# Gated cross-attention followed by a routed expert feed-forward layer

A Trainium2 kernel in raw Bass, and a series of changes to it. Each change is traced through the code, then its result is given.

For each batch the kernel runs 64 score tiles through a pipeline whose stages lag one another by a fixed number of steps. The tensor engine writes scores into `sc_bank`, the vector engine masks them into `prob` with a row extreme in `negmax`, and the scalar or GpSimd engine shifts them. The tensor engine then transposes the tile into `tr_bank`, the scalar engine's Exp moves it to `pt`, and `weigh` accumulates into `pv_bank`. Projections, normalisation and routing are slotted between the steps and take turns on the two `sp_bank` banks, counted by `s_m` and `s_md`. Every hand-over is a semaphore count, and after the last batch's tiles the banks are used again for the experts' hidden layers.

## The inputs

The reference program's inputs, by name, type and shape:

~~~text
x: float32 [4, 512, 256]
ctx_1024: float32 [4, 512, 256]
mask_Bx1xSxS2_ik1: int32 [4, 1, 512, 512]
g_xattn: float32 [1]
g_ffn: float32 [1]
L0_xattn_adj: float32 [512, 512]
L0_xattn_Wq: float32 [256, 256]
L0_xattn_bq: float32 [256]
L0_xattn_Wk: float32 [256, 256]
L0_xattn_bk: float32 [256]
L0_xattn_Wv: float32 [256, 256]
L0_xattn_bv: float32 [256]
L0_xattn_Wo: float32 [256, 256]
L0_xattn_bo: float32 [256]
L0_ffn_gate_w: float32 [8, 256]
L0_ffn_w1: float32 [8, 256, 1024]
L0_ffn_b1: float32 [8, 1024]
L0_ffn_w2: float32 [8, 1024, 256]
L0_ffn_b2: float32 [8, 256]
~~~

## The kernel

This version passes the check below. Parts that the changes do not touch are left out, as marked.

~~~python
from contextlib import ExitStack
import concourse.bass as bass
from concourse import mybir
ALU = mybir.AluOpType
ACT = mybir.ActivationFunctionType
AX = mybir.AxisListType
F32 = mybir.dt.float32
BF16 = mybir.dt.bfloat16
I32 = mybir.dt.int32
ds = bass.ds
P = 128
EPS = 1e-5
SHUT = 1e28
BIG = 3e38
K_PARTS = (3, 3, 2)
PAIRS = sum(K_PARTS)
def build(nc, x, ctx_in, mask, g_xattn, g_ffn, adj, Wq, bq, Wk, bk, Wv, bv, Wo, bo,
          gate_w, w1, b1, w2, b2, out):
    B, S, E = x.shape
    X, _, DFF = w1.shape
    D = P // PAIRS
    H = E // D
    QT = S // P
    EC = E // P
    FC = DFF // P
    TOK = B * S
    NT = TOK // P
    SLOTS = NT + X - 1
    SLOTS_R = SLOTS + SLOTS % 2
    KNOWN = TOK - TOK // B
    EARLY = -(-(KNOWN - X * (P - 1)) // P)
    LATE = SLOTS - EARLY
    LATE_R = SLOTS_R - EARLY
    EROWS = 3
    EOUT = 4
    assert LATE % 2 == 0
    HG = 4
    NG = H // HG
    QH = 2
    GROUPS = QH * NG
    QPG = QT // QH
    TPG = QPG * HG
    TILES = GROUPS * TPG
    HALF = S // QH
    VW = 32
    NQ = P // (HG * D)
    assert (D, H, E, S) == (16, 16, 256, 512)
    NB = 6
    NS = 3
    NTB = 2
    LT = 4
    LE = 4
    LP = LE + 1
    LO = LP + QT
    LAG = LO + 1
    FIRST_ACT = (5, PAIRS, 0, 0)
    ACT_SHIFTS = (3, 6)
    def act_shifts(n):
        return n // 8 * len(ACT_SHIFTS) + sum(1 for i in range(n % 8) if i in ACT_SHIFTS)
    def pool_shifts(n):
        return n - act_shifts(n)
    def before(n, bufs):
        t = n % TILES
        if t >= bufs:
            return n - bufs
        if n < TILES:
            return None
        return n - t - 1 - (TILES - 1 - t) % bufs
    PRO = ["Wq", "Wk", "small", "next x", "next x", "next ctx", "next ctx", "next q", "next k", "next q", "next k",
           "Wv", "Wo", "gate"]
    PRE = len(PRO)
    FIRST_NEXT = PRO.index("next x")
    NEXT = 8
    TAIL_A = [(15, "heads", 0), (18, "heads", 1), (23, "turn", 0), (25, "turn", 1), (29, "out", 0),
              (33, "out", 1), (38, "normed", 0), (41, "normed", 1), (43, "gate", (0, 1)), (51, "rank", 0)]
    USES = sorted([(10, "values", 0), (11, "values", 1)] + TAIL_A
# ... lines 77 to 81 left out
    LAST_USES = sorted([(10, "values", 0), (11, "values", 1), (13, "heads", 0), (14, "heads", 1), (16, "turn", 0),
# ... lines 83 to 86 left out
    NEXT_USES = [(k, w, a) for k, w, a in USES if w.startswith("next")]
    ACT_AT, VE_AT, ACT_QK_AT, VE_QK_AT = 1, 1, 2, 3
    OUT_STATS_AT = VE_AT + 1
    OUT_RSTD = ({32: 0, 36: 1, 56: 2, 59: 3}, {23: 0, 25: 1, 55: 2, 57: 3})
    ROW_STEPS = ({36: 0, 39: 1, 59: 2, 63: 3}, {25: 0, 27: 1, 57: 2, 59: 3})
    SHIFT_STEP, EXP_STEP, PICK_STEPS = (45, 33), (46, 34), ((47, 48, 49), (35, 36, 37))
    STATS_STEPS, RSTD_STEP, NORM_STEPS = (61, 62, 64, 65), 66, (67, 69, 71, 73)
    CAST_STEPS = {n + VE_QK_AT + 1: (i, w, a) for i, (n, w, a) in enumerate(USES)
                  if w in ("next q", "next k")}
    SPLIT_STEPS = {n + 1: use for n, use in CAST_STEPS.items()}
    SLOT_STEPS, SCATTERED_STEP = ((53, 55, 57, 59), (41, 43, 45, 47)), (72, 60)
    TABLE_STEPS = (41, 42, 43, 44, 45, 48, 49, 50, 51, 52, 57, 58)
    INDEX_STEP = TILES - 2
    ABS_STEPS = {29: 0, 34: 1, 40: 2, 45: 3}
    SHUT_STEPS = {31: 0, 36: 1, 44: 2, 48: 3}
    MASK_STEPS, LATE_MASK_STEPS = {42: 0, 44: 1}, {13: 2, 15: 3}
    WV_STEP, WO_STEP, GATE_STEP, FIRST_NORM_STEPS = 2, 4, 6, (2, 3, 4, 5)
    assert min(USES)[0] >= LAG and max(USES)[0] + 3 < LAG + TILES
    PER = len(USES)
    LAST_SHIFT = len(LAST_USES) - PER
    assert PER % 2 == 0 and len(NEXT_USES) == NEXT
    def at_step(uses, n):
        return [(i, w, a) for i, (k, w, a) in enumerate(uses) if k == n]
    def ready(b, i):
        return b * PER + (PRE + i + 1)
    def free(b, i):
        return b * (PER // 2) + (PRE + i) // 2
    def first_next(j):
        return FIRST_NEXT + j - PRE
    def setup_at(what):
        return PRO.index(what) - PRE
    with ExitStack() as st:
        def sb(name, shape, dt=F32):
            return st.enter_context(nc.sbuf_tensor(name, shape, dt))
        def sem(name):
            return st.enter_context(nc.semaphore(name))
# ... lines 123 to 215 left out
        bank = [st.enter_context(nc.psum_tensor(f"bank{i}", [P, 512], F32)) for i in range(8)]
        sc_bank, tr_bank, pv_bank, sp_bank = bank[0:NS], bank[NS:NS + NTB], bank[5], bank[6:8]
        x1_d = nc.dram_tensor("x1_d", [TOK + 1, E], F32, kind="Internal").ap()
        xn_d = nc.dram_tensor("xn_d", [TOK + 1, E], F32, kind="Internal").ap()
        slot_d = nc.dram_tensor("slot_d", [X * TOK + P, 2], I32, kind="Internal").ap()
# ... lines 221 to 231 left out
                "small", "gatew", "bcast", "x", "ctx", "mask", "const", "m", "stat", "mv",
                "rstd", "xn", "p0", "rest", "p1", "parts", "stack", "adjm", "penal", "v",
                "score", "xT", "masked", "shact", "shpool", "trans", "cact", "abs", "pv", "osb", "tg", "vinit")]
        s_wraw = [sem(f"wraw{w}") for w in range(4)]
        s_waited = [sem("waited0"), sem("waited1")]
        t_x, t_out = ([sem(f"{n}{k}") for k in range(2)] for n in ("t_xres", "t_out"))
        s_adj, s_perm = sem("adj"), sem("perm")
        s_first = [sem(f"first{g}") for g in range(NG)]
        r_fill, f_free = sem("r_fill"), sem("f_free")
        s_eps, t_eps, s_half = sem("eps"), sem("t_eps"), sem("half")
        s_md = [sem("md0"), sem("md1")]
        (t_rinv, t_attn, t_atT, t_x1, t_stat, t_mv, t_rstd, t_row, t_x2T, t_rowfree, r_dve, t_ones) = [
            sem("t_" + n) for n in (
# ... lines 245 to 262 left out
        def h_bank(u, c):
            return bank[1 + 2 * u + c // 4][:, (c % 4) * P:(c % 4 + 1) * P]
        def y_bank(u):
            return bank[5 + u][:, 0:E]
        def early_y_bank(s):
            return y_bank(0 if s == 1 else s % 2)
        block = st.enter_context(nc.Block())
        def wait_apart(eng, s, value):
            eng.wait_ge(s, value)
            eng.sem_inc(s_waited[eng is nc.vector], 1)
        FIRST = 16 * 2 * PAIRS
        STACKED = NQ * FIRST
        def place_of(h):
# ... lines 276 to 291 left out
        def _(sp):
# ... lines 293 to 302 left out
            sp.dma_start(maski[:], m_v[0]).then_inc(s_mask, 16)
            sp.dma_start(adjr[:], adj_v).then_inc(s_adj, 16)
            load_w(2)
            load_w(3)
            sp.dma_start(gate_r, gate_w).then_inc(s_gatew, 16)
            for dst, src in ((bvb[:], bv), (bob[:], bo)):
                sp.dma_start(dst, src.rearrange("(o e) -> o e", o=1).to_broadcast([P, E])).then_inc(s_bcast, 16)
            for n, g in enumerate((g_xattn, g_ffn)):
                sp.dma_start(gr[:, n:n + 1], g.rearrange("(o e) -> o e", o=1).to_broadcast([P, 1])).then_inc(s_bcast, 16)
            sp.wait_ge(s_xT, 2)
            sp.dma_start(xin[:], x_v[1]).then_inc(s_x, 16)
            sp.wait_ge(s_xT, 4)
            sp.dma_start(cin[:], c_v[1]).then_inc(s_ctx, 16)
            for m in range(EC):
                for g in range(NQ):
                    for t in range(2):
                        sp.wait_ge(s_parts, 2 * m + t + 1)
                        stack_in(sp, ds(0, 1), t, g, m, m + 1, range(FIRST_ACT[m * NQ + g] if t == 1 else 0, PAIRS),
                                 s_first[m * NQ + g])
            def load_xres(t, u):
                sp.dma_start(xres[:, u], xt_v[ds(t, 1)].rearrange("b p e -> p (b e)")).then_inc(t_x[u], 16)
            def rows_out(b, t, k):
                u = k % 2
                sp.wait_ge(t_row, b * 4 + k + 1)
                sp.dma_start(x1_d[ds((t + u) * P, P), :], rows[:, u, 0:E]).then_inc(t_out[u], 16)
                sp.dma_start(xn_d[ds((t + u) * P, P), :], rows[:, u, E:2 * E]).then_inc(t_out[u], 16)
            def next_xres(b, nxt, k):
                sp.wait_ge(t_x1, b * 4 + k + 1)
# ... lines 331 to 351 left out
            for b in range(B - 1):
# ... lines 353 to 363 left out
                for side in range(2):
                    sp.wait_ge(s_parts, (b + 1) * 4 + 3 + side)
                    for g in range(NQ):
                        stack_in(sp, par, side, g, 0, EC, range(PAIRS), s_stack)
# ... lines 368 to 405 left out
            def load_slots(j, v, after=None):
# ... lines 407 to 409 left out
                sp.dma_start(slots[:, ds(j + EARLY, 1), :].rearrange("p s a -> p (s a)"),
                             slot_d[ds(at, P), :]).then_inc(r_slots[v], 16)
            def load_w1(j, v, after=None):
                e = sp.value_load(eid[0:1, ds(j + EARLY, 1)], min_val=0, max_val=X - 1)
                if after is not None:
# ... lines 415 to 431 left out
        def _(po):
            po.memset(ident[:], 0.0).then_inc(s_const, 1)
            po.memset(ones[:], 1.0).then_inc(s_const, 1)
            po.memset(minus_half[:], -0.5).then_inc(s_half, 1)
            po.memset(shut[:], SHUT).then_inc(s_half, 1)
# ... lines 437 to 440 left out
            def norm(b):
                wait_apart(po, s_mv, b * QT + QT)
                po.tensor_scalar(mv[:, :, 1], mv[:, :, 1], EPS, None, ALU.add).then_inc(s_eps, 1)
                po.wait_ge(s_eps, b + 1)
                po.tensor_tensor(rstd[:], mv[:, :, 1], minus_half[:], ALU.pow).then_inc(s_rstd, 1)
# ... lines 446 to 472 left out
            po.memset(logit[:], 0.0).then_inc(t_ones, 1)
            po.memset(empty[:, :, 0], TOK).then_inc(r_init, 1)
            po.memset(empty[:, :, 1], 0).then_inc(r_init, 1)
            po.memset(zrow, 0.0).then_inc(r_init, 1)
            po.wait_ge(r_init, 3)
            po.dma_start(slot_d[0:X * TOK].rearrange("(p s) a -> p s a", p=P), empty[:]).then_inc(r_fill, 16)
            po.dma_start(slot_d[X * TOK:], empty[:, 0]).then_inc(r_fill, 16)
            for d in (x1_d, xn_d):
                po.dma_start(d[TOK:TOK + 1, :], zrow).then_inc(r_fill, 16)
            def mask(b, qt):
                wait_apart(po, s_penal, b * QT + qt + 1)
                po.tensor_tensor(adjm[:, qt], adjr[:, qt], maski[:, qt].bitcast(F32), ALU.subtract
                                 ).then_inc(s_adjm, 1)
            def cast(b, i, t, m):
                wait_apart(po, s_md[i % 2], free(b, i) + 1)
                po.tensor_copy(parts[:, t, 1, m], rest[:]).then_inc(s_p1, 1)
            def split(t, m, nxt):
                po.wait_ge(s_p1, nxt * 4 + (2 * m + t + 1))
                po.tensor_tensor(parts[:, t, 2, m], rest[:], parts[:, t, 1, m], ALU.subtract).then_inc(s_parts, 1)
            po.wait_ge(s_adj, 16)
            for qt in range(QT // 2):
                mask(0, qt)
            norm(1)
            def tail_rstd(b, k):
                u = k % 2
                wait_apart(po, t_mv, b * 4 + k + 1)
                po.tensor_scalar(mv2[:, u, 1:2], mv2[:, u, 1:2], EPS, None, ALU.add).then_inc(t_eps, 1)
                po.wait_ge(t_eps, b * 4 + k + 1)
                po.tensor_tensor(rstd2[:, u:u + 1], mv2[:, u, 1:2], minus_half[:, 0:1],
# ... lines 502 to 514 left out
            def early_index():
                wait_apart(po, e_slots, 16 * EARLY)
                po.tensor_copy(eidx[:], slots[:, 0:EARLY, 0]).then_inc(e_idx, 1)
                wait_apart(po, e_idx, 1)
            def early_normed(s):
                if s >= EROWS:
                    wait_apart(po, f_xt, s - EROWS + 1)
                po.indirect_dma_start(erow[s % EROWS][1], None, xn_d,
                                      bass.IndirectOffsetOnAxis(ap=eidx[:, s:s + 1], axis=0)
                                      ).then_inc(e_row[s % EROWS], 16)
            def early_x(s):
                if s >= EROWS:
                    wait_apart(po, f_out, s - EROWS + 1)
                po.indirect_dma_start(erow[s % EROWS][0], None, x1_d,
                                      bass.IndirectOffsetOnAxis(ap=eidx[:, s:s + 1], axis=0)
                                      ).then_inc(e_x1[s % EROWS], 16)
# ... lines 531 to 535 left out
            def step(b, n, last=False):
                if (n < TILES or not last) and n % 8 not in ACT_SHIFTS:
                    m = n % TILES % NB
                    wait_apart(po, s_masked, b * TILES + n + 1)
                    po.tensor_scalar(prob[:, m], prob[:, m], -1.0, negmax[:, m:m + 1], ALU.mult, ALU.add
                                     ).then_inc(s_shpool, 1)
                if n in OUT_RSTD[last]:
                    tail_rstd(b, OUT_RSTD[last][n])
                if n == SLOT_STEPS[last][0]:
                    pairs(b)
                if n in SLOT_STEPS[last]:
                    to_slots(SLOT_STEPS[last].index(n))
                if n == SCATTERED_STEP[last]:
                    slots_written(b)
                if n in LATE_MASK_STEPS:
                    if b > 0 and LATE_MASK_STEPS[n] == QT // 2:
                        wait_apart(po, s_masked, b * TILES)
                    mask(b, LATE_MASK_STEPS[n])
                if last:
                    if n == INDEX_STEP:
                        early_index()
                    return
                if n == RSTD_STEP and b + 2 < B:
                    norm(b + 2)
                if n in CAST_STEPS:
                    i, what, m = CAST_STEPS[n]
                    cast(b, i, int(what == "next k"), m)
                if n in SPLIT_STEPS:
                    i, what, m = SPLIT_STEPS[n]
                    split(int(what == "next k"), m, b + 1)
                if n in MASK_STEPS:
                    if MASK_STEPS[n] == 0:
                        wait_apart(po, s_masked, b * TILES + TILES // 2)
                    mask(b + 1, MASK_STEPS[n])
            po.wait_ge(r_fill, 64)
            for n in range(LAG):
                step(0, n)
            for b in range(B - 1):
                for n in range(LAG, LAG + TILES):
                    step(b, n)
            for n in range(LAG, LAG + TILES):
                step(B - 1, n, True)
            early_normed(0)
            early_normed(1)
            early_x(0)
            early_normed(2)
            early_x(1)
            early_x(2)
            for k in range(2):
                tail_rstd(B, k)
# ... lines 586 to 623 left out
            early_scatter(4)
            def hand_on(j, i, v, gi, first=False, more=True):
                if more:
                    wait_apart(po, f_xt, j + (EARLY + 1))
# ... lines 628 to 643 left out
        def _(pe):
            def bank_free(b, i):
                k = PRE + i
                if b > 0 or k >= 2:
                    pe.wait_ge(s_md[k % 2], free(b, i))
                return sp_bank[k % 2]
            pe.wait_ge(s_const, 3)
            def turn_w(w, i):
                pe.wait_ge(s_wraw[w], 16)
                o = bank_free(0, i)
                for k in range(EC):
                    for m in range(EC):
                        mm = pe.transpose(o[:, k * E + m * P:k * E + (m + 1) * P],
                                          wraw[:, w, m, k * P:(k + 1) * P], ident[:])
                mm.then_inc(s_m, 1)
            def keep_busy(n):
                for _ in range(n):
                    pe.matmul(bank[0][:, 0:2 * P], ones[:], ident[:].bitcast(BF16), start=True, stop=True)
            keep_busy(15)
            turn_w(0, setup_at("Wq"))
            keep_busy(16)
            turn_w(1, setup_at("Wk"))
            pe.wait_ge(s_small, 48)
            pe.wait_ge(s_perm, 1)
            nr, nq = X * FC, 2 * EC
            o = bank_free(0, setup_at("small"))
            pe.transpose(o[:, 0:nr], rowsm, ident[0:nr, 0:nr])
            pe.transpose(o[:, nr:nr + nq], rowsp.rearrange("c g d h -> c (g d h)"), ident[0:nq, 0:nq]).then_inc(s_m, 1)
            def turn_in(b, i, src, k):
                o = bank_free(b, i)
                for t in range(QT):
                    mm = pe.transpose(o[:, t * P:(t + 1) * P], src[:, t, k * P:(k + 1) * P], ident[:])
                mm.then_inc(s_m, 1)
            def project(b, i, w, src, m, k):
                o = bank_free(b, i) if k == 0 else sp_bank[i % 2]
                mm = pe.matmul(o[:], wT[:, w, k, m * P:(m + 1) * P], src[:, k],
                               start=k == 0, stop=k == EC - 1)
                if k == EC - 1:
                    mm.then_inc(s_m, 1)
            def next_use(b, i, what, k, nxt):
                if what == "next x":
                    if k == 0:
                        pe.wait_ge(s_xn, nxt * QT + QT)
                    turn_in(b, i, xin, k)
                if what == "next ctx":
                    if k == 0:
                        pe.wait_ge(s_ctx, nxt * 16 + 16)
                    turn_in(b, i, cin, k)
                if what == "next q":
                    if k == 0:
                        pe.wait_ge(s_xT, nxt * 4 + 2)
                    project(b, i, 0, xT, k, 0)
                if what == "next k":
                    if k == 0:
                        pe.wait_ge(s_xT, nxt * 4 + 4)
                    project(b, i, 1, cT, k, 0)
            def next_rest(b, i, what, k):
                if what == "next q":
                    project(b, i, 0, xT, k, 1)
                if what == "next k":
                    project(b, i, 1, cT, k, 1)
            def values(b, i, h):
                o = bank_free(b, i)
                for t in range(2):
                    for k in range(EC):
                        mm = pe.matmul(o[:, t * E:(t + 1) * E], cT[:, k, (2 * h + t) * P:(2 * h + t + 1) * P],
                                       wT[:, 2, k], start=k == 0, stop=k == EC - 1)
                mm.then_inc(s_m, 1)
            def tail_use(b, i, what, k):
                if what == "rank":
# ... lines 714 to 720 left out
                    for t in range(QT - 1):
                        for t2 in range(t + 1, QT):
                            mm = pe.matmul(o[:, t2 * X:(t2 + 1) * X], ones[:], onehot[:, t], start=False,
                                           stop=t == QT - 2)
                    mm.then_inc(s_m, 1)
                    return
                if what == "gate":
                    pe.wait_ge(t_x2T, b * 4 + k[-1] + 1)
                    o = bank_free(b, i)
                    for j, kk in enumerate(k):
                        for c in range(EC):
                            mm = pe.matmul(o[:, j * X:(j + 1) * X], x2T[:, kk % 2, c], gateT[:, c],
                                           start=c == 0, stop=c == EC - 1)
                    mm.then_inc(s_m, 1)
                    return
                u = k % 2
# ... lines 737 to 751 left out
                if what == "normed":
                    pe.wait_ge(t_row, b * 4 + k + 1)
                    o = bank_free(b, i)
                    for c in range(EC):
                        mm = pe.transpose(o[:, c * P:(c + 1) * P], rows[:, u, E + c * P:E + (c + 1) * P],
                                          ident[:])
                mm.then_inc(s_m, 1)
            def scores(b, par, n):
                g, qt, q2, h, j = tile_of(n)
                m = n % TILES % NS
                if before(n, NS) is not None:
                    pe.wait_ge(s_masked, b * TILES + (before(n, NS) + 1))
                q = stack[:, par, 0, place_of(h), qt * P:(qt + 1) * P].rearrange("p o q -> p (o q)")
                k = stack[:, par, 1, place_of(h), :].rearrange("p o q -> p (o q)")
                pe.matmul(sc_bank[m][:], q, k, start=True, stop=True).then_inc(s_score, 1)
            def transposes(b, n):
                if n % 8 in ACT_SHIFTS:
                    pe.wait_ge(s_shact, b * act_shifts(TILES) + act_shifts(n + 1))
                else:
                    pe.wait_ge(s_shpool, b * pool_shifts(TILES) + pool_shifts(n + 1))
                if n >= NTB:
                    pe.wait_ge(s_cact, b * TILES + (n - NTB + 1))
                for c in range(QT):
                    mm = pe.transpose(tr_bank[n % NTB][:, c * P:(c + 1) * P], prob[:, n % TILES % NB, c * P:(c + 1) * P],
                                      ident[:])
                mm.then_inc(s_trans, 1)
            def weigh(b, g, c):
                if c == 0:
                    pe.wait_ge(s_cact, b * TILES + TPG * (g + 1))
                    pe.wait_ge(s_osb, b * GROUPS + (g + 2))
                hg = g % NG
                for j in range(HG):
                    mm = pe.matmul(pv_bank[32 * j:32 * j + 32, (g % 2) * HALF:(g % 2 + 1) * HALF],
                                   vals[:, c, hg * HG + j, :], pt[:, g % 2, c, j, :],
                                   start=c == 0, stop=c == QT - 1)
                if c == QT - 1:
                    mm.then_inc(s_pv, 1)
            def step(b, n, uses, last=False):
                if n < TILES or not last:
                    if n < NG * TPG and n % TPG == 0 and b == 0:
                        pe.wait_ge(s_first[n // TPG], FIRST)
                    if n == TILES:
                        pe.wait_ge(s_stack, b * STACKED + STACKED)
                    scores(b, ds((b + n // TILES) % 2, 1), n)
                if LT <= n and (n < TILES + LT or not last):
                    transposes(b, n - LT)
                if n >= LP + TPG and (n - LP) % TPG in (0, 2):
                    g, c = divmod(n - LP - TPG, TPG)
                    if g == 0 and c == 0:
                        pe.wait_ge(s_v, b * 2 + 2)
                    weigh(b, g, c)
                    weigh(b, g, c + 1)
                for i, what, k in at_step(uses, n - 1):
                    if what.startswith("next"):
                        next_rest(b, i, what, k)
                for i, what, k in at_step(uses, n):
                    if what == "heads" and k == 2:
                        pe.wait_ge(s_osb, b * GROUPS + (NG + 2))
                    if what == "values":
                        values(b, i, k)
                    elif what.startswith("next"):
                        next_use(b, i, what, k, b + 1)
                    else:
                        tail_use(b, i, what, k)
            keep_busy(8)
            for j, (n, what, k) in enumerate(NEXT_USES):
                next_use(0, first_next(j), what, k, 0)
                next_rest(0, first_next(j), what, k)
            pe.wait_ge(s_parts, 2)
            keep_busy(46)
            pe.wait_ge(t_ones, 2)
            for n in range(LAG):
                step(0, n, USES)
                if n == WV_STEP:
                    turn_w(2, setup_at("Wv"))
                if n == WO_STEP:
                    turn_w(3, setup_at("Wo"))
                if n == GATE_STEP:
                    pe.wait_ge(s_gatew, 16)
                    o = bank_free(0, setup_at("gate"))
                    for k in range(EC):
                        mm = pe.transpose(o[:, k * X:(k + 1) * X], gate_r[:, k * P:(k + 1) * P], ident[0:X, 0:X])
                    mm.then_inc(s_m, 1)
            for b in range(B - 1):
                for n in range(LAG, LAG + TILES):
                    step(b, n, USES)
            def early_turn(s):
                pe.wait_ge(e_row[s % EROWS], 16 * (s // EROWS + 1))
                for k in range(EC):
                    mm = pe.transpose(xg_bank(s % 2)[:, k * P:(k + 1) * P],
                                      erow[s % EROWS][1][:, k * P:(k + 1) * P], ident[:])
                mm.then_inc(f_xt, 1)
            def early_hidden(s, half):
                u = s % 2
                w = s % len(ew1)
                if half == 0:
                    pe.wait_ge(e_w1[w], 16 * (s // len(ew1) + 1))
                    pe.wait_ge(f_xgT, s + 1)
                for c in range(half * FC // 2, (half + 1) * FC // 2):
                    for k in range(EC):
                        mm = pe.matmul(h_bank(u, c), ew1[w][:, k, c * P:(c + 1) * P], xgT[:, u, k],
                                       start=k == 0, stop=k == EC - 1)
                    mm.then_inc(f_h, 1)
            def early_y(s, half):
                u = s % 2
                e = pe.value_load(eid[0:1, s:s + 1], min_val=0, max_val=X - 1)
# ... lines 858 to 865 left out
                    mm.then_inc(f_y, 1)
            def last_tail(what, k=0):
                i = next(i for i, (n, w, a) in enumerate(TAIL_A) if w == what and (what == "gate" or a == k))
                tail_use(B, i + LAST_SHIFT, what, TAIL_A[i][2])
            for n in range(LAG, TILES + LT):
                step(B - 1, n, LAST_USES, True)
            for c in range(QT):
                weigh(B - 1, GROUPS - 1, c)
            pe.wait_ge(s_masked, B * TILES)
            pe.wait_ge(e_eid, 1)
            early_turn(0)
            early_hidden(0, 0)
            pe.wait_ge(s_osb, B * GROUPS + 2)
            last_tail("heads", 0)
            last_tail("heads", 1)
            early_hidden(0, 1)
            early_turn(1)
            last_tail("turn", 0)
# ... lines 884 to 941 left out
        def _(act):
            def turned_w(w, i):
                act.wait_ge(s_m, ready(0, i))
                act.activation(wT[:, w], sp_bank[i % 2][:].rearrange("p (k f) -> p k f", k=EC), ACT.Copy,
                               ).then_inc(s_md[i % 2], 1)
            def turned_heads(w, i):
                act.wait_ge(s_m, ready(0, i))
                act.activation(wT[:, w].rearrange("p k (g d h) -> p (k g) h d", g=E // (HG * D), d=D),
                               sp_bank[i % 2][:].rearrange("p (g h d) -> p g h d", h=HG, d=D), ACT.Copy,
# ... lines 951 to 953 left out
            act.activation(rowsp.rearrange("c g d h -> c g h d"), rowsq.rearrange("c (g h d) -> c g h d", h=HG, d=D),
                           ACT.Copy).then_inc(s_perm, 1)
            turned_heads(1, setup_at("Wk"))
            small = setup_at("small")
            act.wait_ge(s_m, ready(0, small))
            act.activation(colsm[:], sp_bank[small % 2][:, 0:X * FC + 2 * EC], ACT.Copy).then_inc(s_tg, 1)
            act.wait_ge(s_tg, 1)
            act.activation(bqc, bqc, ACT.Copy, scale=float(D) ** -0.5).then_inc(s_md[small % 2], 1)
            act.wait_ge(s_md[small % 2], free(0, small) + 1)
            def next_use(b, i, what, k, nxt):
                o = sp_bank[i % 2]
                act.wait_ge(s_m, ready(b, i))
                if what in ("next x", "next ctx"):
                    dst = xT if what == "next x" else cT
                    act.activation(dst[:, k], o[:], ACT.Copy).then_inc(s_xT, 1)
                    act.wait_ge(s_xT, nxt * 4 + (1 if what == "next x" else 3) + k)
                    act.sem_inc(s_md[i % 2], 1)
                else:
                    t = int(what == "next k")
                    if nxt == 1:
                        for g in range(NG):
                            act.wait_ge(s_first[g], FIRST)
                    if nxt > 1:
                        act.wait_ge(s_stack, (nxt - 1) * STACKED)
                    act.activation(parts[:, t, 0, k], o[:], ACT.Identity,
                                   bias=(bqc, bkc)[t][:, k:k + 1]).then_inc(s_p0, 1)
            def tail_use(b, i, what, k):
                if what not in ("turn", "normed"):
                    return
                act.wait_ge(s_m, ready(b, i))
                dst, done = (atT, t_atT) if what == "turn" else (x2T, t_x2T)
                act.activation(dst[:, k % 2], sp_bank[i % 2][:, 0:E].rearrange("p (k q) -> p k q", k=EC),
                               ACT.Copy).then_inc(done, 1)
                act.wait_ge(done, b * 4 + k + 1)
                act.sem_inc(s_md[i % 2], 1)
# ... lines 989 to 999 left out
            def step(b, n, uses, last=False):
                c = n - LE
                if 0 <= c and (c < TILES or not last):
                    g, qt, q2, h, j = tile_of(c)
                    act.wait_ge(s_trans, b * TILES + c + 1)
                    if c >= 2 * TPG:
                        act.wait_ge(s_pv, b * GROUPS + (c // TPG - 1))
                    act.activation(pt[:, g % 2, :, j, q2 * P:(q2 + 1) * P],
                                   tr_bank[c % NTB][:].rearrange("p (c q) -> p c q", c=QT),
                                   ACT.Exp).then_inc(s_cact, 1)
                if n >= LO + TPG and (n - LO) % TPG == 0:
                    g = (n - LO) // TPG - 1
                    act.wait_ge(s_pv, b * GROUPS + g + 1)
                    act.activation(o_sb[:, g % NG, g // NG], pv_bank[:, (g % 2) * HALF:(g % 2 + 1) * HALF],
                                   ACT.Copy).then_inc(s_osb, 1)
                if n in ABS_STEPS and not last:
                    take_abs(b + 1, ABS_STEPS[n])
                if n in SHUT_STEPS and not last:
                    shut_out(b + 1, SHUT_STEPS[n])
                for i, what, k in at_step(uses, n - ACT_AT):
                    if what in ("next x", "next ctx"):
                        next_use(b, i, what, k, b + 1)
                    elif not what.startswith("next"):
                        tail_use(b, i, what, k)
                for i, what, k in at_step(uses, n - ACT_QK_AT):
                    if what in ("next q", "next k"):
                        next_use(b, i, what, k, b + 1)
                if n == EXP_STEP[last]:
                    route_exp(b)
                if (n < TILES or not last) and n % 8 in ACT_SHIFTS:
                    m = n % TILES % NB
                    act.wait_ge(s_masked, b * TILES + n + 1)
                    act.activation(prob[:, m], prob[:, m], ACT.Identity, scale=-1.0,
                                   bias=negmax[:, m:m + 1]).then_inc(s_shact, 1)
            act.wait_ge(s_half, 2)
            for j, (n, what, k) in enumerate(NEXT_USES):
# ... lines 1036 to 1042 left out
                if (what, k) == ("next q", 1):
                    act.wait_ge(s_parts, 2)
                    stack_in(act, ds(0, 1), 1, 0, 0, 1, range(FIRST_ACT[0]), s_first[0])
            stack_in(act, ds(0, 1), 1, 1, 0, 1, range(FIRST_ACT[1]), s_first[1])
# ... lines 1047 to 1049 left out
            for n in range(LAG):
# ... lines 1051 to 1055 left out
                if n == GATE_STEP:
                    gate = setup_at("gate")
                    act.wait_ge(s_m, ready(0, gate))
                    act.activation(gateT[:].rearrange("p k x -> p (k x)"), sp_bank[gate % 2][:, 0:EC * X],
                                   ACT.Copy).then_inc(s_md[gate % 2], 1)
                    act.wait_ge(s_bcast, 64)
                    act.activation(tg[:], gr[:], ACT.Tanh).then_inc(s_tg, 1)
            for b in range(B - 1):
                for n in range(LAG, LAG + TILES):
                    step(b, n, USES)
            def turned_rows(s, u):
                act.wait_ge(f_xt, s + 1)
                act.activation(xgT[:, u], xg_bank(u).rearrange("p (k q) -> p k q", k=EC),
                               ACT.Copy).then_inc(f_xgT, 1)
            def hidden(s, u, e, half):
                act.wait_ge(f_h, s * FC + (half + 1) * (FC // 2))
                for c in range(half * FC // 2, (half + 1) * FC // 2):
                    act.activation(hT[:, u, c], h_bank(u, c), ACT.Relu, bias=b1c[:, ds(e * FC + c, 1)]
                                   ).then_inc(f_hT, 1)
            def expert_of(s):
                return act.value_load(eid[0:1, ds(s, 1)], min_val=0, max_val=X - 1)
            def last_tail(what, k):
                i = next(i for i, (n, w, a) in enumerate(TAIL_A) if w == what and a == k)
                tail_use(B, i + LAST_SHIFT, what, k)
            for n in range(LAG, TILES + LE):
                step(B - 1, n, LAST_USES, True)
            act.wait_ge(s_pv, B * GROUPS)
            act.activation(o_sb[:, (GROUPS - 1) % NG, (GROUPS - 1) // NG],
                           pv_bank[:, (GROUPS - 1) % 2 * HALF:((GROUPS - 1) % 2 + 1) * HALF], ACT.Copy).then_inc(s_osb, 1)
            turned_rows(0, 0)
            act.wait_ge(e_eid, 1)
            e = expert_of(0)
            hidden(0, 0, e, 0)
            hidden(0, 0, e, 1)
            turned_rows(1, 1)
            last_tail("turn", 0)
# ... lines 1092 to 1124 left out
        def _(ve):
            def norm_stats(b, t):
                ve.wait_ge(s_x, b * 16 + 16)
                ve.bn_stats(stats[:, t], xin[:, t]).then_inc(s_stat, 1)
                wait_apart(ve, s_stat, b * QT + t + 1)
                ve.bn_aggr(mv[:, t], stats[:, t]).then_inc(s_mv, 1)
            def norm(b, t):
                ve.wait_ge(s_rstd, b + 1)
                ve.tensor_scalar(xin[:, t], xin[:, t], mv[:, t, 0:1], rstd[:, t:t + 1],
                                 ALU.subtract, ALU.mult).then_inc(s_xn, 1)
            def next_use(b, i, what, m, nxt):
                if what not in ("next q", "next k"):
                    return
                t = int(what == "next k")
                k = 2 * m + t + 1
                ve.wait_ge(s_p0, nxt * 4 + k)
                if nxt > 0 or k > 1:
                    ve.wait_ge(s_parts, nxt * 4 + (k - 1))
                ve.scalar_tensor_tensor(out=rest[:], in0=sp_bank[i % 2][:], scalar=(bqc, bkc)[t][:, m:m + 1],
                                        in1=parts[:, t, 0, m], op0=ALU.add, op1=ALU.subtract
                                        ).then_inc(s_md[i % 2], 1)
            def values(b, i, h):
                ve.wait_ge(s_m, ready(b, i))
                for t in range(2):
                    ins = ve.tensor_tensor(vals[:, 2 * h + t, :, 0:D],
# ... lines 1150 to 1155 left out
            def tail_use(b, i, what, k):
                o = sp_bank[i % 2]
                if what == "heads":
                    u = k % 2
                    o4 = o[:].rearrange("p (h w) -> p h w", w=VW)
                    ve.wait_ge(s_m, ready(b, i))
                    ve.reciprocal(rinv[:, u], o4[:, :, D]).then_inc(t_rinv, 1)
                    ve.wait_ge(t_rinv, b * 4 + k + 1)
                    ve.tensor_tensor(attn[:, u].rearrange("p (h d) -> p h d", d=D), o4[:, :, 0:D],
                                     rinv[:, u].rearrange("p (h o) -> p h o", o=1).to_broadcast([P, H, D]),
                                     ALU.mult).then_inc(t_attn, 1)
                    ve.wait_ge(t_attn, b * 4 + k + 1)
                    ve.sem_inc(s_md[i % 2], 1)
                if what == "out":
                    u = k % 2
                    r = rows[:, u]
                    ve.wait_ge(s_m, ready(b, i))
                    ve.wait_ge(t_x[u], b * 32 + (8 * (k - u) + 16))
                    ve.wait_ge(t_rowfree, b * 4 + k + 1)
                    ve.tensor_tensor(r[:, 0:E], o[:, 0:E], bob[:], ALU.add).then_inc(s_md[i % 2], 1)
                    ve.wait_ge(s_md[i % 2], free(b, i) + 1)
                    ve.scalar_tensor_tensor(out=r[:, 0:E], in0=r[:, 0:E], scalar=tg[:, 0:1], in1=xres[:, u],
                                            op0=ALU.mult, op1=ALU.add).then_inc(t_x1, 1)
                if what == "gate":
                    ve.wait_ge(s_m, ready(b, i))
                    t = (k[0] + 2) % 4
                    ve.tensor_copy(logit[:, t:t + len(k), :].rearrange("p t x -> p (t x)"),
                                   o[:, 0:len(k) * X]).then_inc(s_md[i % 2], 1)
                if what == "rank":
                    ve.wait_ge(s_m, ready(b, i))
                    place_tokens(b, i, o)
# ... lines 1187 to 1202 left out
            ROUTE_LINKS = 9
# ... lines 1204 to 1284 left out
            def step(b, n, uses, last=False):
                if n < TILES or not last:
# ... lines 1287 to 1290 left out
                    if before(n, NB) is not None:
                        ve.wait_ge(s_trans, b * TILES + (before(n, NB) + 1))
                    wait_apart(ve, s_score, b * TILES + n + 1)
                    ve.tensor_tensor_reduce(out=prob[:, m % NB], in0=sc_bank[m % NS][:], in1=adjm[:, qt],
                                            scale=-1.0, scalar=BIG, op0=ALU.add, op1=ALU.min,
                                            accum_out=negmax[:, m % NB:m % NB + 1]).then_inc(s_masked, 1)
                for i, what, k in at_step(uses, n - VE_AT):
                    if what == "values":
# ... lines 1299 to 1352 left out
            for j, (n, what, m) in enumerate(NEXT_USES):
                i = first_next(j)
                next_use(0, i, what, m, 0)
                if what in ("next q", "next k"):
                    t = int(what == "next k")
                    ve.wait_ge(s_md[i % 2], free(0, i) + 1)
                    ve.tensor_copy(parts[:, t, 1, m], rest[:]).then_inc(s_p1, 1)
                    ve.wait_ge(s_p1, 2 * m + t + 1)
                    ve.tensor_tensor(parts[:, t, 2, m], rest[:], parts[:, t, 1, m], ALU.subtract
                                     ).then_inc(s_parts, 1)
            for t in range(QT):
                norm_stats(1, t)
            for n in range(LAG):
                step(0, n, USES)
                if n in FIRST_NORM_STEPS:
                    norm(1, FIRST_NORM_STEPS.index(n))
            ve.wait_ge(s_tg, 2)
            ve.wait_ge(s_bcast, 64)
            ve.wait_ge(s_vinit, 2)
            ve.wait_ge(s_const, 19)
            ve.wait_ge(t_ones, 2)
            ve.wait_ge(r_fill, 64)
            ve.sem_inc(t_rowfree, 2)
            ve.sem_inc(r_free, 1)
            ve.sem_inc(s_osb, 2)
            for b in range(B - 1):
                for n in range(LAG, LAG + TILES):
                    step(b, n, USES)
# ... lines 1381 to 1396 left out
            def last_tail(what, k=0):
                i = next(i for i, (n, w, a) in enumerate(TAIL_A) if w == what and (what == "gate" or a == k))
                tail_use(B, i + LAST_SHIFT, what, TAIL_A[i][2])
                return i + LAST_SHIFT
# ... lines 1401 to 1444 left out
            then(ve.scalar_tensor_tensor(out=bf_l, in0=slot_l, scalar=float(P), in1=bf_l, op0=ALU.mult, op1=ALU.add))
            ve.tensor_scalar(base_i[:, EARLY:], bf_l, least[:, 0:1], float(X * TOK), ALU.add, ALU.min).then_inc(r_eid, 1)
            for s in range(2, EARLY):
                early_out(s)
# ... lines 1449 to 1465 left out
_INS = ["x", "ctx_1024", "mask_Bx1xSxS2_ik1", "g_xattn", "g_ffn", "L0_xattn_adj", "L0_xattn_Wq",
        "L0_xattn_bq", "L0_xattn_Wk", "L0_xattn_bk", "L0_xattn_Wv", "L0_xattn_bv", "L0_xattn_Wo",
        "L0_xattn_bo", "L0_ffn_gate_w", "L0_ffn_w1", "L0_ffn_b1", "L0_ffn_w2", "L0_ffn_b2"]
def kernel(**inputs):
# ... lines 1470 to 1474 left out
    for name in _INS:
        a = np.ascontiguousarray(inputs[name])
        arrays[f"in_{name}"] = a
        args.append(nc.dram_tensor(f"in_{name}", a.shape, mybir.dt.from_np(a.dtype), kind="ExternalInput").ap())
    shape = inputs["x"].shape
    out = nc.dram_tensor("out_y", shape, F32, kind="ExternalOutput").ap()
# ... lines 1481 to 1484 left out
~~~

## The check

Each version is built for the chip and then run in the instruction-level simulator with its race detector on. The run must end, and the outputs must be finite and agree with the reference within bounds. A version can fail by a data race (a PSUM bank conflict among them), a semaphore race, a deadlock, NaN or inf, wrong values, a read of memory that it has not written, or a refusal by the build. The simulator fills memory that was never written with NaN and refuses most reads of bytes that still belong to an earlier tile.

## Change 1, to the kernel above

~~~diff
--- before.py
+++ after.py
@@ -46,8 +46,8 @@
     NQ = P // (HG * D)
     assert (D, H, E, S) == (16, 16, 256, 512)
     NB = 6
-    NS = 3
-    NTB = 2
+    NS = 2
+    NTB = 3
     LT = 4
     LE = 4
     LP = LE + 1
@@ -769,10 +769,10 @@
                     pe.wait_ge(s_shact, b * act_shifts(TILES) + act_shifts(n + 1))
                 else:
                     pe.wait_ge(s_shpool, b * pool_shifts(TILES) + pool_shifts(n + 1))
-                if n >= NTB:
-                    pe.wait_ge(s_cact, b * TILES + (n - NTB + 1))
+                if before(n, NTB) is not None:
+                    pe.wait_ge(s_cact, b * TILES + (before(n, NTB) + 1))
                 for c in range(QT):
-                    mm = pe.transpose(tr_bank[n % NTB][:, c * P:(c + 1) * P], prob[:, n % TILES % NB, c * P:(c + 1) * P],
+                    mm = pe.transpose(tr_bank[n % TILES % NTB][:, c * P:(c + 1) * P], prob[:, n % TILES % NB, c * P:(c + 1) * P],
                                       ident[:])
                 mm.then_inc(s_trans, 1)
             def weigh(b, g, c):
@@ -1005,7 +1005,7 @@
                     if c >= 2 * TPG:
                         act.wait_ge(s_pv, b * GROUPS + (c // TPG - 1))
                     act.activation(pt[:, g % 2, :, j, q2 * P:(q2 + 1) * P],
-                                   tr_bank[c % NTB][:].rearrange("p (c q) -> p c q", c=QT),
+                                   tr_bank[c % TILES % NTB][:].rearrange("p (c q) -> p c q", c=QT),
                                    ACT.Exp).then_inc(s_cact, 1)
                 if n >= LO + TPG and (n - LO) % TPG == 0:
                     g = (n - LO) // TPG - 1
~~~

The change gives the score tiles two PSUM banks and the transpose tiles three, and makes `transposes` and the Exp index `tr_bank` by tile number within a batch, with the `s_cact` wait taken from `before`. Two things are to be checked: whether each `s_cact` wait covers the last reader of its `tr_bank` across the batch wrap, and whether `early_hidden` writes `h_bank` only after those banks' earlier readers finish.

`tr_bank` is now `bank[2:5]`. `transposes` and the Exp both take the tile number modulo 64, then modulo 3, and the Exp waits `s_trans` for its own tile. Inside a batch `before(n, 3)` is n - 3, the previous tile of that bank. Tiles 64, 65 and 66 use entries 0, 1 and 2, and `before` gives 63, 61 and 62, which have the same remainders. The scalar queue is strict FIFO (the Trainium skill, "PSUM — Partial Sum Buffer"), so `s_cact` at `before` + 1 means that reader is done. Exp 63 needs the transposes of tile 63, issued at step 67, and tile 64's wait stands at step 68, so no circle arises.

`h_bank` starts at `bank[1]`, a score bank whose vector reads all precede `pe.wait_ge(s_masked, B * TILES)`. Banks 2 to 4 are read by Exps. The last group's `weigh` with `c == 0` waits `s_cact` for (B - 1) * 64 + 8 * 8 = B * 64, which is every Exp, and it stands before `early_hidden(0, 0)`. Both sets of readers have finished.

Verdict: it passes the check.

Result: the version passed the check.

## Change 2, on top of change 1

This one passes the check and is taken as given; a later change starts from it.

~~~diff
--- before.py
+++ after.py
@@ -813,25 +813,19 @@
                         next_use(b, i, what, k, b + 1)
                     else:
                         tail_use(b, i, what, k)
-            keep_busy(8)
             for j, (n, what, k) in enumerate(NEXT_USES):
                 next_use(0, first_next(j), what, k, 0)
                 next_rest(0, first_next(j), what, k)
-            pe.wait_ge(s_parts, 2)
-            keep_busy(46)
+            turn_w(2, setup_at("Wv"))
+            turn_w(3, setup_at("Wo"))
+            pe.wait_ge(s_gatew, 16)
+            o = bank_free(0, setup_at("gate"))
+            for k in range(EC):
+                mm = pe.transpose(o[:, k * X:(k + 1) * X], gate_r[:, k * P:(k + 1) * P], ident[0:X, 0:X])
+            mm.then_inc(s_m, 1)
             pe.wait_ge(t_ones, 2)
             for n in range(LAG):
                 step(0, n, USES)
-                if n == WV_STEP:
-                    turn_w(2, setup_at("Wv"))
-                if n == WO_STEP:
-                    turn_w(3, setup_at("Wo"))
-                if n == GATE_STEP:
-                    pe.wait_ge(s_gatew, 16)
-                    o = bank_free(0, setup_at("gate"))
-                    for k in range(EC):
-                        mm = pe.transpose(o[:, k * X:(k + 1) * X], gate_r[:, k * P:(k + 1) * P], ident[0:X, 0:X])
-                    mm.then_inc(s_m, 1)
             for b in range(B - 1):
                 for n in range(LAG, LAG + TILES):
                     step(b, n, USES)
~~~

## Change 3, on top of change 2

~~~diff
--- before.py
+++ after.py
@@ -46,8 +46,8 @@
     NQ = P // (HG * D)
     assert (D, H, E, S) == (16, 16, 256, 512)
     NB = 6
-    NS = 2
-    NTB = 3
+    NS = 3
+    NTB = 2
     LT = 4
     LE = 4
     LP = LE + 1
@@ -769,10 +769,10 @@
                     pe.wait_ge(s_shact, b * act_shifts(TILES) + act_shifts(n + 1))
                 else:
                     pe.wait_ge(s_shpool, b * pool_shifts(TILES) + pool_shifts(n + 1))
-                if before(n, NTB) is not None:
-                    pe.wait_ge(s_cact, b * TILES + (before(n, NTB) + 1))
+                if n >= NTB:
+                    pe.wait_ge(s_cact, b * TILES + (n - NTB + 1))
                 for c in range(QT):
-                    mm = pe.transpose(tr_bank[n % TILES % NTB][:, c * P:(c + 1) * P], prob[:, n % TILES % NB, c * P:(c + 1) * P],
+                    mm = pe.transpose(tr_bank[n % NTB][:, c * P:(c + 1) * P], prob[:, n % TILES % NB, c * P:(c + 1) * P],
                                       ident[:])
                 mm.then_inc(s_trans, 1)
             def weigh(b, g, c):
@@ -999,7 +999,7 @@
                     if c >= 2 * TPG:
                         act.wait_ge(s_pv, b * GROUPS + (c // TPG - 1))
                     act.activation(pt[:, g % 2, :, j, q2 * P:(q2 + 1) * P],
-                                   tr_bank[c % TILES % NTB][:].rearrange("p (c q) -> p c q", c=QT),
+                                   tr_bank[c % NTB][:].rearrange("p (c q) -> p c q", c=QT),
                                    ACT.Exp).then_inc(s_cact, 1)
                 if n >= LO + TPG and (n - LO) % TPG == 0:
                     g = (n - LO) // TPG - 1
~~~

The change returns to three score banks and two transpose banks, and indexes `tr_bank` by the running tile number with an `s_cact` wait for tile `n - NTB`. Two things are to be checked: whether `transposes` and the Exp name the same `tr_bank` for every tile past `TILES`, and whether the `s_masked` wait in `scores` covers the last reader of each `sc_bank` across the batch wrap.

`tr_bank` is `bank[3:5]`. `transposes` writes `tr_bank[n % NTB]` and the Exp reads `tr_bank[c % NTB]` for the same number, with `NTB` 2. Tile 64 gives entry 0 on both engines and tile 69 gives entry 1. `TILES` is even, so when the next batch's frame goes on at tile 6, entry 0 follows entry 1 and the alternation is unbroken. Tile n waits `s_cact` for `b * TILES + (n - NTB + 1)`, the Exp of tile n - 2, the last reader of that bank. The names agree and each write follows its reader.

`sc_bank` is `bank[0:3]`, and `scores` uses `n % TILES % NS`. Within a batch `before(n, 3)` is n - 3. At tile 64 it gives 63, so the wait is `s_masked` at `b * TILES` + 64. The vector engine adds one to `s_masked` per tile, in tile order, so this count covers all 64 reads of the batch. Tiles 65 and 66 follow on the same queue, their banks already free. Every score bank's last reader is covered across the wrap.

Verdict: it passes the check.

Result: the version passed the check.

## Change 4, to the kernel above

~~~diff
--- before.py
+++ after.py
@@ -96,7 +96,7 @@
     SPLIT_STEPS = {n + 1: use for n, use in CAST_STEPS.items()}
     SLOT_STEPS, SCATTERED_STEP = ((53, 55, 57, 59), (41, 43, 45, 47)), (72, 60)
     TABLE_STEPS = (41, 42, 43, 44, 45, 48, 49, 50, 51, 52, 57, 58)
-    INDEX_STEP = TILES - 2
+    INDEX_STEP, NORMED_STEPS = TILES - 5, (TILES - 5, TILES - 2)
     ABS_STEPS = {29: 0, 34: 1, 40: 2, 45: 3}
     SHUT_STEPS = {31: 0, 36: 1, 44: 2, 48: 3}
     MASK_STEPS, LATE_MASK_STEPS = {42: 0, 44: 1}, {13: 2, 15: 3}
@@ -266,7 +266,7 @@
             return bank[5 + u][:, 0:E]
         def early_y_bank(s):
             return y_bank(0 if s == 1 else s % 2)
-        block = st.enter_context(nc.Block())
+        block = st.enter_context(nc.Block(no_gpsimd_drain=True))
         def wait_apart(eng, s, value):
             eng.wait_ge(s, value)
             eng.sem_inc(s_waited[eng is nc.vector], 1)
@@ -554,6 +554,8 @@
                 if last:
                     if n == INDEX_STEP:
                         early_index()
+                    if n in NORMED_STEPS:
+                        early_normed(NORMED_STEPS.index(n))
                     return
                 if n == RSTD_STEP and b + 2 < B:
                     norm(b + 2)
@@ -575,8 +577,6 @@
                     step(b, n)
             for n in range(LAG, LAG + TILES):
                 step(B - 1, n, True)
-            early_normed(0)
-            early_normed(1)
             early_x(0)
             early_normed(2)
             early_x(1)
@@ -656,9 +656,9 @@
                         mm = pe.transpose(o[:, k * E + m * P:k * E + (m + 1) * P],
                                           wraw[:, w, m, k * P:(k + 1) * P], ident[:])
                 mm.then_inc(s_m, 1)
-            def keep_busy(n):
+            def keep_busy(n, o=bank[0]):
                 for _ in range(n):
-                    pe.matmul(bank[0][:, 0:2 * P], ones[:], ident[:].bitcast(BF16), start=True, stop=True)
+                    pe.matmul(o[:, 0:2 * P], ones[:], ident[:].bitcast(BF16), start=True, stop=True)
             keep_busy(15)
             turn_w(0, setup_at("Wq"))
             keep_busy(16)
@@ -819,9 +819,14 @@
                 next_rest(0, first_next(j), what, k)
             pe.wait_ge(s_parts, 2)
             keep_busy(46)
+            for landed in range(2 * PAIRS - 4, 2 * PAIRS):
+                pe.wait_ge(s_first[0], 16 * landed)
+                keep_busy(3)
             pe.wait_ge(t_ones, 2)
             for n in range(LAG):
                 step(0, n, USES)
+                if n < LT:
+                    keep_busy(5, pv_bank)
                 if n == WV_STEP:
                     turn_w(2, setup_at("Wv"))
                 if n == WO_STEP:
@@ -869,11 +874,11 @@
                 tail_use(B, i + LAST_SHIFT, what, TAIL_A[i][2])
             for n in range(LAG, TILES + LT):
                 step(B - 1, n, LAST_USES, True)
-            for c in range(QT):
-                weigh(B - 1, GROUPS - 1, c)
             pe.wait_ge(s_masked, B * TILES)
             pe.wait_ge(e_eid, 1)
             early_turn(0)
+            for c in range(QT):
+                weigh(B - 1, GROUPS - 1, c)
             early_hidden(0, 0)
             pe.wait_ge(s_osb, B * GROUPS + 2)
             last_tail("heads", 0)
@@ -1079,10 +1084,10 @@
                 tail_use(B, i + LAST_SHIFT, what, k)
             for n in range(LAG, TILES + LE):
                 step(B - 1, n, LAST_USES, True)
+            turned_rows(0, 0)
             act.wait_ge(s_pv, B * GROUPS)
             act.activation(o_sb[:, (GROUPS - 1) % NG, (GROUPS - 1) // NG],
                            pv_bank[:, (GROUPS - 1) % 2 * HALF:((GROUPS - 1) % 2 + 1) * HALF], ACT.Copy).then_inc(s_osb, 1)
-            turned_rows(0, 0)
             act.wait_ge(e_eid, 1)
             e = expert_of(0)
             hidden(0, 0, e, 0)
@@ -1360,8 +1365,9 @@
                     ve.wait_ge(s_p1, 2 * m + t + 1)
                     ve.tensor_tensor(parts[:, t, 2, m], rest[:], parts[:, t, 1, m], ALU.subtract
                                      ).then_inc(s_parts, 1)
-            for t in range(QT):
-                norm_stats(1, t)
+                if (what, m) == ("next q", 1):
+                    for t in range(QT):
+                        norm_stats(1, t)
             for n in range(LAG):
                 step(0, n, USES)
                 if n in FIRST_NORM_STEPS:
~~~

The change issues `early_index` and two `early_normed` gathers inside the last steps, drops the block's GpSimd drain, adds paced `keep_busy` runs, and reorders `early_turn`, `turned_rows` and `norm_stats`. Two things are to be checked: whether the partial counts awaited on `s_first[0]` are well defined with several DMAs incrementing it, and whether all `xn_d` rows that `early_normed` reads are written by then.

`s_first[0]` receives one increment of 16 from each of 16 DMAs. The sync engine issues eight for `t` 0 and three for `t` 1, `range(5, 8)`; the scalar engine issues the other five, `range(FIRST_ACT[0])`. The total is `FIRST`, 256. The new loop waits for `16 * landed` with `landed` from 12 to 15, beginning at 192. The Trainium skill, "DMA: Bandwidth & Descriptors", states that DMA completion is not FIFO per issuing engine and that engines finish independently. Any 12 of the 16 transfers, or shares of all of them, can make up 192, so the wait does not name a fixed set of producers. That is a semaphore race at the first pass of the loop.

A chip would not be harmed by it: the `keep_busy(3)` behind each wait reads only `ones` and `ident`, and `step` still waits for 256 before the first `scores`.

`NORMED_STEPS` is (59, 62), in the last batch's GpSimd steps. GpSimd step 0 waits `s_masked` for tile 0, whose `scores` stands behind the new waits on the tensor queue. The partial counts are therefore met before any gather.

Verdict: it fails with a semaphore race.

Result: the version failed with a semaphore race.

~~~text
SemaphoreRace: PE (I-2089) waits for semaphore $144 first0 >= 192, which can be met by SP (I-73) (incremented it to 16), SP (I-74) (incremented it to 32), SP (I-75) (incremented it to 48), SP (I-76) (incremented it to 64), Activation (I-6391) (incremented it to 80), SP (I-77) (incremented it to 96), Activation (I-6392) (incremented it to 112), SP (I-78) (incremented it to 128), Activation (I-6393) (incremented it to 144), SP (I-79) (incremented it to 160), Activation (I-6394) (incremented it to 176), SP (I-80) (incremented it to 192) and also by SP (I-76) (incremented it to 64), Activation (I-6391) (incremented it to 80), SP (I-77) (incremented it to 96), Activation (I-6392) (incremented it to 112), SP (I-78) (incremented it to 128), Activation (I-6393) (incremented it to 144), SP (I-79) (incremented it to 160), Activation (I-6394) (incremented it to 176), SP (I-80) (incremented it to 192), Activation (I-6395) (incremented it to 208), SP (I-82) (incremented it to 224), SP (I-83) (incremented it to 240): on hardware the wait may pass after either.
~~~

## Change 5, on top of change 1

~~~diff
--- before.py
+++ after.py
@@ -1005,7 +1005,7 @@
                     if c >= 2 * TPG:
                         act.wait_ge(s_pv, b * GROUPS + (c // TPG - 1))
                     act.activation(pt[:, g % 2, :, j, q2 * P:(q2 + 1) * P],
-                                   tr_bank[c % TILES % NTB][:].rearrange("p (c q) -> p c q", c=QT),
+                                   tr_bank[c % NTB][:].rearrange("p (c q) -> p c q", c=QT),
                                    ACT.Exp).then_inc(s_cact, 1)
                 if n >= LO + TPG and (n - LO) % TPG == 0:
                     g = (n - LO) // TPG - 1
~~~

The change makes the Exp on the scalar engine pick its transpose bank by `c % NTB` in place of `c % TILES % NTB`. Two things are to be checked: whether the Exp reads the `tr_bank` that `transposes` filled for the same tile when `c` reaches `TILES`, and whether the `s_cact` wait from `before` still names the last reader of the bank being overwritten.

`transposes` fills `tr_bank[n % TILES % NTB]` with `NTB` 3, and `tr_bank` is `bank[2:5]`. Through tile 63 `c % NTB` names the same bank. For tile 64, the first of the next batch, the tensor engine uses entry 0, `bank[2]`, while the Exp takes 64 % 3 = 1, `bank[3]`. Its `s_trans` wait concerns tile 64, but the bank it reads was filled for tile 61.

`bank[3]` is also where tile 65 goes. Its transposes wait `s_cact` for `before(65, 3)` + 1 = 62, the Exp of tile 61. The last reader is now the Exp of tile 64, which makes the count 65. So the tensor engine may write `bank[3]` during that read, and the Exp's own wait stops at tile 64. Nothing orders the two. By the Trainium skill, "PSUM — Partial Sum Buffer", the hardware does not arbitrate such a pair and the read can return wrong data: a data race.

A second fault is that tile 64 would get tile 61's or tile 65's values. That shows only when outputs are compared, after the race.

Verdict: it fails with a data race.

Result: the version failed with a data race.

~~~text
PsumBankConflict: PSUM bank conflict (core 0): Activation READ(bank3) and the earlier PE WRITE(bank3) both use PSUM bank 3, partitions 0-31, and nothing orders them: the earlier instruction is PE instruction #666 and engine Activation is only synchronized with PE instructions through #661. Two engines may not access one 2048-byte PSUM bank within the same 32-partition quadrant at the same time, reads included and whether or not their bytes overlap (here partitions 0-127 on PE and 0-127 on Activation): the bank is one single-ported RAM per partition and the hardware does not arbitrate. On trn2 the NEFF runs to completion and NRT reports TRAINIUM_NC_ERROR_TYPE_PSUM_COLLISION (NRT_EXEC_COMPLETED_WITH_ERR, code 1004), a colliding read can return corrupted data and a colliding Activation or DVE write is mostly dropped; measured for every pairing of a PE write, an Activation read or write and a DVE read or write in one block, clean across quadrants and across banks. Order the two with a semaphore wait, or put them on different banks. (neuron-cc's scheduler fences such pairs, in a pass concourse does not run; Tile serializes the accesses to each PSUM bank.)
[cut]
~~~

## Change 6, to the kernel above

~~~diff
--- before.py
+++ after.py
@@ -46,8 +46,8 @@
     NQ = P // (HG * D)
     assert (D, H, E, S) == (16, 16, 256, 512)
     NB = 6
-    NS = 3
-    NTB = 2
+    NS = 2
+    NTB = 3
     LT = 4
     LE = 4
     LP = LE + 1
@@ -1005,7 +1005,7 @@
                     if c >= 2 * TPG:
                         act.wait_ge(s_pv, b * GROUPS + (c // TPG - 1))
                     act.activation(pt[:, g % 2, :, j, q2 * P:(q2 + 1) * P],
-                                   tr_bank[c % NTB][:].rearrange("p (c q) -> p c q", c=QT),
+                                   tr_bank[c % TILES % NTB][:].rearrange("p (c q) -> p c q", c=QT),
                                    ACT.Exp).then_inc(s_cact, 1)
                 if n >= LO + TPG and (n - LO) % TPG == 0:
                     g = (n - LO) // TPG - 1
~~~

The change gives the score tiles two PSUM banks and the transpose tiles three, and makes the Exp index `tr_bank` by `c % TILES % NTB`. Two things are to be checked: whether `transposes` and the Exp name the same `tr_bank` for each tile past `TILES`, and whether the `s_cact` wait for tile `n - NTB` covers the last reader of the bank being written across the batch wrap.

`NTB` is 3 and `tr_bank` is `bank[2:5]`. `transposes` still writes `tr_bank[n % NTB]`, while the Exp reads `tr_bank[c % TILES % NTB]`. Through tile 63 the two agree. For tile 64 the tensor engine writes 64 % 3 = 1, `bank[3]`, and the Exp reads 64 % 64 % 3 = 0, `bank[2]`, which still holds tile 63. The banks differ for every tile from 64 to 69, because 64 is not a multiple of 3.

The `s_cact` wait of tile n is `b * TILES + (n - NTB + 1)`. Tile 66 goes to 66 % 3 = 0, `bank[2]`, and in the first batch waits for 66 - 3 + 1 = 64, which covers Exps 0 to 63. The last reader of `bank[2]` is the Exp of tile 64, and its end makes the count 65. The tensor engine may therefore write tile 66 into `bank[2]` while that Exp reads it, a data race on one PSUM bank.

A second fault is that tile 64's Exp takes tile 63's values. That read is ordered after tile 63's write, so it raises nothing until outputs are compared; the race comes first.

Verdict: it fails with a data race.

Result: the version failed with a data race.

~~~text
PsumBankConflict: PSUM bank conflict (core 0): PE WRITE(bank2) and the earlier Activation READ(bank2) both use PSUM bank 2, partitions 0-31, and nothing orders them: the earlier instruction is Activation instruction #152 and engine PE is only synchronized with Activation instructions through #150. Two engines may not access one 2048-byte PSUM bank within the same 32-partition quadrant at the same time, reads included and whether or not their bytes overlap (here partitions 0-127 on Activation and 0-127 on PE): the bank is one single-ported RAM per partition and the hardware does not arbitrate. On trn2 the NEFF runs to completion and NRT reports TRAINIUM_NC_ERROR_TYPE_PSUM_COLLISION (NRT_EXEC_COMPLETED_WITH_ERR, code 1004), a colliding read can return corrupted data and a colliding Activation or DVE write is mostly dropped; measured for every pairing of a PE write, an Activation read or write and a DVE read or write in one block, clean across quadrants and across banks. Order the two with a semaphore wait, or put them on different banks. (neuron-cc's scheduler fences such pairs, in a pass concourse does not run; Tile serializes the accesses to each PSUM bank.)
[cut]
~~~
